# A change to a kernel

A Trainium2 kernel in raw Bass. Each change is traced through the code before it is run; then its result is given, and at the end why.

## The inputs

The reference program's inputs, by name, type and shape:

~~~text
L0_attn_x: float32 [8, 512, 512]
L0_attn_W_DQ: float32 [128, 512]
L0_attn_W_UQ: float32 [2048, 128]
L0_attn_W_QR: float32 [1024, 128]
L0_attn_W_DKV: float32 [128, 512]
L0_attn_W_UK: float32 [2048, 128]
L0_attn_W_UV: float32 [2048, 128]
L0_attn_W_KR: float32 [64, 512]
L0_attn_W_O: float32 [512, 2048]
L0_ffn_gate_w: float32 [8, 512]
L0_ffn_W: float32 [512, 512]
L0_ffn_atoms: float32 [64, 4096]
L0_ffn_expert_atom_weights: float32 [8, 64]
L0_ffn_importance: float32 [8, 4096]
L0_ffn_mask_idx: int32 [4096]
L0_c: float32 [8, 512]
L0_wmod: float32 [512, 3072]
~~~

## The kernel

This version passes the check below. Parts that the changes do not touch are left out, as marked.

~~~python
from contextlib import ExitStack
import concourse.bass as bass
from concourse import mybir
F32 = mybir.dt.float32
F32R = mybir.dt.float32r
I32 = mybir.dt.int32
U32 = mybir.dt.uint32
ALU = mybir.AluOpType
ACT = mybir.ActivationFunctionType
AX = mybir.AxisListType
B, S, D = 8, 512, 512
H, DH, DR, L = 16, 128, 64, 128
P = 128
NT = S // P
KT = D // P
E, NS, NA = 8, 4096, 64
ST = NS // P
# ... lines 18 to 30 left out
STEPS = 4
NEWTON = 3 + 3 * STEPS
def linker(eng, semaphore, base, apart=None):
    count = [0]
    def link(ins):
        count[0] += 1
        ins.then_inc(semaphore, 1)
        eng.wait_ge(semaphore, base + (count[0] + 1))
        if apart:
            apart(eng)
    return link
def build(nc, x, wd, wuq, wuk, wuv, wqr, wo, gate, w, atoms, eaw, imp, idx_col, idx_row, c, wmod, consts, out):
    ctx = ExitStack()
    with ctx:
# ... lines 45 to 50 left out
        x1_d = nc.dram_tensor("x1_d", [B * S, D], F32, kind="Internal").ap()
        table_d = nc.dram_tensor("table_d", [D * D + P, E], F32, kind="Internal").ap()
        arena = sb("arena", [P, 2 * KT * E * D], F32R)
        ew = arena[:, :].rearrange("p (s k e n) -> p s k e n", s=2, k=KT, e=E)
        cut = [0]
        def take(n):
            cut[0] += n
            assert cut[0] <= 2 * KT * E * D
            return arena[:, cut[0] - n:cut[0]]
        ow = take(2 * H * D).rearrange("p (s h n) -> p s h n", s=2, h=H)
# ... lines 61 to 68 left out
        wstage = prob[:, :, :, :].rearrange("p b s n -> p (b s n)")[:, 0:8 * P].rearrange("p (u s n) -> p u s n", u=2, s=4)
        hw = sb("hw", [P, 2, 4, P], F32R)
        wdr = sb("wdr", [P, 2, KT, 3, P], F32R)
# ... lines 72 to 75 left out
        cosin, bound = con[:, 0:S], con[:, S:2 * S]
        ident, fold, later = (con[:, 2 * S + n * P:2 * S + (n + 1) * P] for n in range(3))
        iota8, trash = con[:, 2 * S + 3 * P:2 * S + 3 * P + 8], con[:, 2 * S + 3 * P + 8:2 * S + 3 * P + 9]
        ones = con[:, 2 * S + 3 * P + 9:2 * S + 4 * P + 9]
# ... lines 80 to 90 stand in the diff
        esum = tmp[:, 2, :]
        eq = tmp[:, 2, :].rearrange("p (u a n) -> p u a n", u=2, a=2)
        wdraw = work[:, 0:KT * 3 * P].rearrange("p (k g n) -> p k g n", k=KT, g=3)
        wrows = small[:, 0:KT * D].rearrange("p (k n) -> p k n", k=KT)
        hT = small[:, 0:2 * KT * P].rearrange("p (u k n) -> p u k n", u=2, k=KT)
        grow = sb("grow", [P, D])
        cT = grow[:, 0:4 * KT * B].rearrange("p (a k b) -> p a k b", a=4, k=KT)
        went = grow[:, 4 * KT * B:4 * KT * B + ST * E].rearrange("p (t e) -> p t e", e=E)
        st6 = sb("st6", [P, NT, 6])
        mv = sb("mv", [P, NT, 2])
        rstd = sb("rstd", [P, NT])
        rl = sb("rl", [P, 2, NT])
        nr = sb("nr", [P, 3, NT])
        modT = sb("modT", [P, 4, KT, B])
        modb = sb("modb", [P, 4, KT])
        gate_sb = sb("gate_sb", [P, KT, E])
        went2 = sb("went2", [P, ST, E])
        wcur = sb("wcur", [P, 1, E])
        smx = sb("smx", [E, 3, NA])
        sms = sb("sms", [E, 4])
        smT = sb("smT", [NA, E])
        sidx = sb("sidx", [P, 4, ST], I32)
        sidf = sb("sidf", [P, 5, ST])
        dest = sb("dest", [P, ST], U32)
# ... lines 115 to 119 left out
        gt = sb("gt", [P, 2, 3, E])
        lg = sb("lg", [P, 2, E])
        atoms_sb = work[0:NA, 0:NS // 2]
        sig = clipped[:, 0:3 * ST * E].rearrange("p (a t e) -> p a t e", a=3, e=E)
        ps = ctx.enter_context(nc.psum_tensor("ps", [P, 8, S], F32))
        setA, setB = [ps[:, 3, 0:P], ps[:, 0, 0:P]], [ps[:, 4, :], ps[:, 1, :]]
        SC = [ps[:, 0, :], ps[:, 1, :], ps[:, 2, :]]
        QP, RP, VP = ps[:, 3, :], ps[:, 4, :], ps[:, 5, :]
        OP = [ps[:, 6, :], ps[:, 7, :]]
        LC = ps[:, 2, 2 * P:2 * P + NT]
        names = """con_in c_in wd_in wd_hi wd_lo g_in silu_e silu modT_mm modT_ev row_mm row_ev gates_out
# ... lines 131 to 142 stand in the diff
            eng.sem_inc(s["passed"], 1)
        w_slot = [sem(f"head_w_in{n}") for n in range(2)]
        mod_slot = [sem(f"mod_in{n}") for n in range(2)]
        raw_slot = [sem(f"raw_in{n}") for n in range(2)]
        set_slot = [sem(f"set_out{n}") for n in range(2)]
        tab_slot = [sem(f"tab_in{n}") for n in range(4)]
        x_slot = [sem(f"xt_in{n}") for n in range(NT)]
        y_slot = [sem(f"y_out{n}") for n in range(NT)]
        block = ctx.enter_context(nc.Block())
        x_t = x.rearrange("(b t p) d -> b p t d", t=NT, p=P)
        x1_t = x1_d.rearrange("(b t p) d -> b p t d", t=NT, p=P)
        x1_tile = x1_d.rearrange("(n p) d -> n p d", p=P)
# ... lines 155 to 157 left out
        wo_t = wo.rearrange("(h d) n -> h d n", d=DH)
        table_k = table_d[0:D * D, :].rearrange("(k p r) e -> k p (r e)", k=KT, p=P)
        table_quarter = table_d[0:D * D, :].rearrange("(k p f r) e -> k f p r e", k=KT, p=P, f=4)
        xt = [xres[:, n, :] for n in range(NT)]
# ... lines 162 to 169 stand in the diff
            for name in counters:
                sp.sem_inc(s[name], 1 + free.get(name, 0))
            for stored in y_slot + set_slot:
                sp.sem_inc(stored, 1)
# ... lines 174 to 190 left out
            sp.dma_start(wdraw, wd.rearrange("(k p) g n -> p k g n", p=P)).then_inc(s["wd_in"], 16)
            def head_raw(h, u):
                for n, src in enumerate((wuq_t, wuk_t, wuv_t)):
                    sp.dma_start(rawf[:, u, n * L:(n + 1) * L], src[h]).then_inc(raw_slot[u], 16)
                sp.dma_start(rawf[:, u, 3 * L:3 * L + D], wo_t[h]).then_inc(raw_slot[u], 16)
                sp.dma_start(rawf[:, u, 3 * L + D:4 * L + D], wqr[h]).then_inc(raw_slot[u], 16)
            def store_head(h, u):
                need(sp, "set_hi", h * 3 + 6)
                need(sp, "set_lo", h * 3 + 6)
                sp.dma_start(head_w[h], wstage[:, u].bitcast(F32)).then_inc(set_slot[u], 16)
# ... lines 201 to 206 stand in the diff
                for u in range(2):
                    store_head(m * 2 + u, u)
                    head_raw(m * 2 + (u + 2), u)
            for u in range(2):
# ... lines 211 to 213 left out
            sp.wait_ge(s["gates_out"], 16)
            need(sp, "wd_lo", 1)
            for slot in range(2):
                sp.dma_start(hw[:, slot].bitcast(F32), head_w[slot]).then_inc(w_slot[slot], 16)
            def next_weights(used, head, slot):
                need(sp, "qr_mm", used)
                sp.dma_start(hw[:, slot].bitcast(F32), head_w[head]).then_inc(w_slot[slot], 16)
            def load_tokens(b):
                sp.dma_start(xin, x_t[b]).then_inc(s["x_in"], 16)
            def load_residual(b):
# ... lines 224 to 230 stand in the diff
                with sp.Fori(0, (H - 6) // 2) as m:
                    for j in range(2):
# ... lines 233 to 239 stand in the diff
            need(sp, "tr", KT)
            load_tokens(1)
            def batch(b, more):
                weights_of_batch(b)
                need(sp, "tr", b * KT + 2 * KT)
                if more:
                    load_tokens(b + 2)
# ... lines 247 to 249 left out
                if more:
                    apart(sp)
                load_residual(b + 1)
            with sp.Fori(0, B - 2) as b:
# ... lines 254 to 272 stand in the diff
                if more:
                    sp.dma_start(xt[n], x1_tile[t + NT]).then_inc(x_slot[n], 16)
            with sp.Fori(0, B - 1) as b:
                need(sp, "y", b * NT)
                sp.dma_start(grow[:, :], gates_d[b, D:2 * D].partition_broadcast(P)).then_inc(s["gb_in"], 16)
                for n in range(NT):
                    outputs(b, b * NT + n, n, True)
            sp.dma_start(grow[:, :], gates_d[B - 1, D:2 * D].partition_broadcast(P)).then_inc(s["gb_in"], 16)
            for n in range(NT):
                outputs(B - 1, (B - 1) * NT + n, n, False)
            for n in range(NT):
                sp.wait_ge(y_slot[n], 16 * B + 1)
        @block.gpsimd
        def _(pool):
# ... lines 287 to 298 stand in the diff
                need(pool, "cur", n * 2 + 2)
                apart(pool)
                pool.indirect_dma_start(table_d, bass.IndirectOffsetOnAxis(ap=dcur[:, 0:1], axis=0), wcur[:, 0, :], None,
                                        compute_op=ALU.add).then_inc(s["scat"], 16)
# ... lines 303 to 309 stand in the diff
                for t in some:
                    need(pool, "o_add", b * (H * NT) + (H - 1) * NT + (t + 2))
# ... lines 312 to 321 stand in the diff
                link = linker(pool, s["newton"], b * (4 * STEPS), apart)
                for n in range(STEPS):
                    link(pool.tensor_tensor(a, y, y, ALU.mult))
                    link(pool.tensor_tensor(a, a, v, ALU.mult))
                    link(pool.tensor_scalar(a, a, -0.5, 1.5, ALU.mult, ALU.add))
                    link(pool.tensor_tensor(y if n < STEPS - 1 else rstd[:, :], a, y, ALU.mult))
            def sum_first(h):
                need(pool, "lcol", h)
                need(pool, "e32", h * 3 + 1)
                apart(pool)
                pool.tensor_copy(esum[:, 0:P], expo[:, 0:P]).then_inc(s["esum_step"], 1)
            def sum_rest(h):
                need(pool, "e32", h * 3 + 2)
                pool.tensor_tensor(esum[:, P:S], expo[:, P:S], expo[:, S:2 * S - P], ALU.add).then_inc(s["esum_step"], 1)
                need(pool, "esum_step", h * 3 + 2)
                pool.tensor_tensor(esum[:, 3 * P:S], esum[:, 3 * P:S], expo[:, 2 * S - P:2 * S], ALU.add).then_inc(s["esum_step"], 1)
                need(pool, "esum_step", h * 3 + 3)
                need(pool, "e32", h * 3 + 3)
                pool.tensor_tensor(esum[:, 2 * P:S], esum[:, 2 * P:S], expo[:, 2 * S:PCOLS], ALU.add).then_inc(s["esum"], 1)
            def step(h, parity, q=True):
                if q:
                    low_rope(h + 1, 1 - parity)
                sum_first(h)
                sum_rest(h)
            def heads(b, tokens):
                with pool.Fori(0, SCAT_B - 1) as m:
# ... lines 348 to 352 left out
                if tokens is not None:
# ... lines 354 to 356 left out
                scattered(b * SCAT_B + (SCAT_B - 1))
            def first_heads(h, b):
                for n in range(2):
                    low_rope(h + (n + 1), 1 - n)
# ... lines 361 to 367 stand in the diff
            with pool.Fori(0, B - 1) as b:
                heads(b, b + 1)
# ... lines 370 to 376 stand in the diff
                act.activation(dst, src, ACT.Copy).then_inc(s[done], 1)
            need(act, "sm", 1)
            act.activation(smx[:, 1, :], smx[:, 0, :], ACT.Exp, bias=sms[:, 0:1], accum_out=sms[:, 1:2]).then_inc(s["sm_e"], 1)
            act.wait_ge(s["imp_in"], 16)
# ... lines 381 to 385 left out
            for k in range(KT):
                act.dma_start(table_k[k].rearrange("p (r n) -> p r n", n=S // 2),
                              zeros.rearrange("p (r n) -> p r n", r=1).broadcast_to([P, 2 * E, S // 2])).then_inc(s["zero_out"], 16)
            act.dma_start(table_d[D * D:D * D + P, :], zeros[:, 0:E]).then_inc(s["zero_out"], 16)
            act.wait_ge(s["wd_in"], 16)
            copy(wdr[:, 0], wdraw, "wd_hi")
            with act.Fori(0, H // 2) as m:
                for u in range(2):
                    act.wait_ge(raw_slot[u], m * 80 + 80)
                    act.wait_ge(set_slot[u], m * 16 + 1)
                    copy(wstage[:, u, 2, :], rawf[:, u, 3 * L + D:4 * L + D], "set_hi")
                    need(act, "setA", m * 2 + (u + 1))
                    copy(wstage[:, u, 0, :], setA[u], "set_hi")
                    need(act, "setB", m * 2 + (u + 1))
                    act.activation(ow[:, 0, m * 2 + u, :], setB[u], ACT.Copy).then_inc(s["set_hi"], 1)
            def high_query(head, parity):
                need(act, "q_mm", head + 1)
                copy(qs[:, parity, 0, :], QP, "q_hi")
                need(act, "qr_t", head + 1)
                copy(qs[:, parity, 2, :], qrot, "qr_hi")
            def exps(head, parity, g):
                cols = slice(GOFF[g], GOFF[g] + GCOLS[g])
                need(act, "s_clip", head * 3 + (g + 1))
                act.activation(prob[:, parity, 0, cols], clipped[:, cols], ACT.Exp, scale=SCALE).then_inc(s["e_hi"], 1)
                need(act, "e_hi", head * 3 + (g + 1))
                act.activation(expo[:, cols], clipped[:, cols], ACT.Exp, scale=SCALE).then_inc(s["e32"], 1)
# ... lines 412 to 414 left out
            def high_token(b, k):
# ... lines 416 to 421 left out
                act.activation(h1t[k % 2], [QP, RP][k % 2], ACT.Identity,
                               bias=modb[:, 0, k:k + 1], scale=modb[:, 1, k:k + 1]).then_inc(s["h1_ev"], 1)
                need(act, "h1_ev", b * KT + (k + 1))
                copy(h1r[:, 0, k, :], h1t[k % 2], "h1_hi")
            def latents(b, h):
# ... lines 427 to 432 left out
                copy(ck32, RP, "ck32")
                if h is not None:
# ... lines 435 to 437 left out
                copy(kr[:, 0, :], SC[1], "kr_hi")
                need(act, "ckt_mm", b + 1)
                act.activation(ck[:, 0, :, :], SC[2].rearrange("p (t n) -> p t n", t=NT), ACT.Copy).then_inc(s["ckt_hi"], 1)
            def step(h, parity, q=True, v=True, e=True, tokens=None):
                if q:
                    high_query(h + 1, 1 - parity)
                for g in range(3):
                    if e:
                        exps(h, parity, g)
                    if tokens is not None:
                        high_token(tokens, g)
                if tokens is not None:
                    high_token(tokens, 3)
                if v:
                    high_attn(h - 1, 1 - parity)
            def heads(b, tokens):
                step(b * H + 1, 1)
                with act.Fori(1, NPAIR - 1) as p:
                    h = b * H + p * 2
                    step(h, 0)
                    step(h + 1, 1)
                step(b * H + (H - 2), 0)
# ... lines 460 to 465 stand in the diff
                heads(b, b + 1)
                latents(b + 1, b * H + H)
                step(b * H + H, 0, v=False)
            heads(B - 1, None)
            high_attn(B * H - 1, 1)
            with act.Fori(0, KT) as k:
                for n in range(4):
                    need(act, "ew_f", k * 4 + (n + 1))
                    act.activation(ew[:, 0, k, :, n * QD:(n + 1) * QD], tab[n].rearrange("p n e -> p e n"),
                                   ACT.Copy).then_inc(s["ew_hi"], 1)
            def modulate(t, u):
                need(act, "tr2", t + 1)
                for k in range(KT):
                    act.activation(hT[:, u, k, :], ps[:, 6, k * P:(k + 1) * P], ACT.Identity,
                                   bias=modb[:, 2, k:k + 1], scale=modb[:, 3, k:k + 1]).then_inc(s["h_ev"], 1)
# ... lines 481 to 484 left out
            need(act, "modb2", 1)
            modulate(0, 0)
            with act.Fori(0, B - 1) as b:
                for n in range(1, NT):
                    modulate(b * NT + n, n % 2)
                need(act, "modb2", b + 2)
# ... lines 491 to 494 left out
        def _(pe):
# ... lines 496 to 501 left out
            pe.transpose(VP[0:NA, 0:E], smx[:, 2, :], ident[0:E, 0:E]).then_inc(s["sm_tr"], 1)
# ... lines 503 to 511 left out
            for m in range(ST // 2):
                for u in range(2):
                    need(pe, "eq", m * 2 + (u + 1))
                    pe.matmul(SC[1 + u][:, m * E:(m + 1) * E], eq[:, u, 0, :], went[:, m * 2 + u, :], start=True, stop=True).then_inc(s["eq_mm"], 1)
# ... lines 516 to 529 left out
            with pe.Fori(0, H // 2) as m:
                for u in range(2):
# ... lines 532 to 534 left out
                    pe.matmul(setA[u], rawf[:, u, 0:L], rawf[:, u, L:2 * L], start=True, stop=True).then_inc(s["setA"], 1)
                    pe.matmul(setB[u], rawf[:, u, 2 * L:3 * L], rawf[:, u, 3 * L:3 * L + D], start=True, stop=True).then_inc(s["setB"], 1)
# ... lines 537 to 540 left out
            def queries(head, parity, nw):
                pe.wait_ge(w_slot[parity], nw * 16 + 16)
                need(pe, "q_hi", head)
                need(pe, "q_lo", head)
                split3(QP, lambda i: hw[:, parity, i, :], lambda i: cq[:, i, :]).then_inc(s["q_mm"], 1)
                need(pe, "qr_t", head)
                split3(RP, lambda i: hw[:, parity, 2 + i, :], lambda i: cq[:, i, :]).then_inc(s["qr_mm"], 1)
            def scores(head, parity, g):
# ... lines 549 to 554 left out
                for i, c0 in GROUPS[g]:
# ... lines 556 to 558 left out
                    split3(o, lambda k: ckT[:, k, keys], lambda k: qs[:, parity, k, i * P:S], last=False)
                    mm = split3(o, lambda k: kr[:, k, keys], lambda k: qs[:, parity, 2 + k, i * P:S], first=False)
                mm.then_inc(s["s_mm"], 1)
            def values(head, parity):
                need(pe, "a_lo", head)
                for n, (g, i, c0) in enumerate(PE_ORDER):
                    if n != 2:
                        need(pe, "e_lo", head * 3 + (g + 1))
                    cols = slice(GOFF[g] + c0, GOFF[g] + c0 + S - i * P)
                    mm = split3(VP[:, i * P:S], lambda k: ck[:, k, i, :], lambda k: prob[:, parity, k, cols], first=(n == 0), last=(n == 3))
                mm.then_inc(s["pv_mm"], 1)
            def columns_of_sums(head):
                need(pe, "esum", head + 1)
                need(pe, "rl", head)
                need(pe, "s_clip", head * 3 + 3)
                for t in range(NT):
                    mm = pe.matmul(LC[:, t:t + 1], esum[:, t * P:(t + 1) * P], ones[:, 0:1], start=True, stop=True)
                mm.then_inc(s["lcol"], 1)
            def project(head, j, place, t):
                if t == 0:
                    need(pe, "a_lo", head + 1)
                need(pe, "o_add", head * NT + t)
                split3(OP[t % 2], lambda k: attn[:, j, k, t * P:(t + 1) * P], lambda k: ow[:, k, place, :]).then_inc(s["o_mm"], 1)
            def transpose_tokens(b, k):
                need(pe, "norm", b * NT + NT)
                if k >= 2:
                    need(pe, "h1_ev", b * KT + (k - 1))
# ... lines 586 to 593 stand in the diff
                def out(t):
                    if h is not None:
# ... lines 596 to 612 stand in the diff
                queries(b * H, 0, b * NPAIR)
                need(pe, "kr_t", b + 1)
                pe.matmul(SC[1], fold, krot, start=True, stop=True).then_inc(s["kr_fold"], 1)
                need(pe, "ck32", b + 1)
                if h is not None:
                    need(pe, "rl", h)
                for t in range(NT):
                    mm = pe.transpose(SC[2][:, t * P:(t + 1) * P], ck32[:, t * P:(t + 1) * P], ident)
                mm.then_inc(s["ckt_mm"], 1)
            def step(h, parity, nw=None, v=None, o=None, sc=True, tokens=None, first=None):
                if nw is not None:
                    queries(h + 1, 1 - parity, nw)
                if first is not None:
                    need(pe, "kr_lo", first + 1)
                    need(pe, "ckt_lo", first + 1)
                if v:
                    columns_of_sums(v[0])
                for g in range(3):
                    if sc:
                        scores(h, parity, g)
                    if tokens is not None:
# ... lines 634 to 636 left out
                if tokens is not None:
# ... lines 638 to 681 left out
            def experts(t, u, some):
                for e in some:
                    need(pe, "e_acc", t * E + (e + 1))
                    for k in range(KT):
                        mm = split3(ps[:, e % 4, :], lambda i: hTr[:, u, i, k, :], lambda i: ew[:, i, k, e, :],
                                    first=(k == 0), last=(k == KT - 1))
# ... lines 688 to 704 left out
        def _(dve):
# ... lines 706 to 711 left out
            V.tensor_scalar(sms[:, 0:1], sms[:, 2:3], -1.0, None, ALU.mult).then_inc(s["sm"], 1)
            need(dve, "sm_e", 1)
            link(V.reciprocal(sms[:, 3:4], sms[:, 1:2]))
            V.tensor_scalar(smx[:, 2, :], smx[:, 1, :], sms[:, 3:4], None, ALU.mult).then_inc(s["sm"], 1)
            need(dve, "sm_tr", 1)
            V.tensor_copy(smT[:, :], VP[0:NA, 0:E]).then_inc(s["smT_ev"], 1)
# ... lines 718 to 721 left out
            V.tensor_tensor(went[:, :, :].rearrange("p t e -> p (t e)"), SC[0][:, 0:ST * E], sig[:, 1, :, :].rearrange("p t e -> p (t e)"), ALU.mult).then_inc(s["ent"], 1)
# ... lines 723 to 725 left out
            V.tensor_tensor(cT[:, 3, :, :], cT[:, 0, :, :], cT[:, 1, :, :], ALU.mult).then_inc(s["silu"], 1)
# ... lines 727 to 733 left out
            with dve.Fori(0, ST // 2) as m:
                need(dve, "eq_mm", m * 2)
                need(dve, "later", m * 2)
                for u in range(2):
# ... lines 738 to 740 left out
                    V.scalar_tensor_tensor(out=eq[:, u, 1, :], in0=here, scalar=col, in1=later, op0=ALU.is_equal, op1=ALU.mult,
                                           accum_out=sidf[:, 2, bass.ds(m * 2 + u, 1)]).then_inc(s["later"], 1)
            need(dve, "later", ST)
            need(dve, "eq_mm", ST)
            w2 = went2[:, :, :].rearrange("p (m u) e -> p u m e", u=2)
            for u in range(2):
                link(V.tensor_copy(w2[:, u], SC[1 + u][:, 0:ST // 2 * E].rearrange("p (m e) -> p m e", e=E)))
            link(V.tensor_scalar(sidf[:, 3, :], sidf[:, 2, :], 0.0, None, ALU.is_gt))
            link(V.tensor_scalar(sidf[:, 2, :], sidf[:, 0, :], trash, None, ALU.subtract))
            link(V.tensor_tensor(sidf[:, 4, :], sidf[:, 2, :], sidf[:, 3, :], ALU.mult))
            link(V.tensor_tensor(sidf[:, 3, :], sidf[:, 0, :], sidf[:, 4, :], ALU.subtract))
# ... lines 752 to 754 left out
            for n in range(4):
                link(V.tensor_scalar(modT[:, n], mt[:, n], 1.0 if n % 2 else 0.0, None, ALU.add))
            for n, bank in enumerate((QP, RP)):
                row, aux = mrow[:, n * D:(n + 1) * D], mrow2[:, n * D:(n + 1) * D]
                link(V.tensor_scalar(row, bank[0:B, :], 0.0, 2.0, ALU.is_ge, ALU.mult))
# ... lines 760 to 776 stand in the diff
                for step in range(STEPS):
                    link(V.scalar_tensor_tensor(out=a, in0=y, scalar=-0.5, in1=y, op0=ALU.mult, op1=ALU.mult))
                    link(V.tensor_tensor(a, a, v, ALU.mult))
                    link(V.scalar_tensor_tensor(out=y if step < STEPS - 1 else rstd[:, t0:t0 + n], in0=a, scalar=1.5, in1=y,
                                                op0=ALU.add, op1=ALU.mult))
            def first_root(link, t0, n, done):
                v = nr[:, 0, t0:t0 + n]
                bits = nr.bitcast(I32)
                link(V.tensor_scalar(v, mv[:, t0:t0 + n, 1], EPS, None, ALU.add))
                link(V.tensor_scalar(bits[:, 2, t0:t0 + n], bits[:, 0, t0:t0 + n], 1, None, ALU.logical_shift_right))
                ins = V.tensor_scalar(bits[:, 1, t0:t0 + n], bits[:, 2, t0:t0 + n], -1.0, float(0x5F3759DF), ALU.mult, ALU.add)
                if done:
                    ins.then_inc(s[done], 1)
                else:
                    link(ins)
            def rotate(head):
                need(dve, "qr_mm", head + 1)
                need(dve, "qr_lo", head)
                V.tensor_tensor(qrot, RP, cosin, ALU.mult).then_inc(s["qr_t"], 1)
            def low_query(head, parity):
                need(dve, "q_hi", head + 1)
                V.tensor_tensor(qs[:, parity, 1, :], QP, qs[:, parity, 0, :].bitcast(F32), ALU.subtract).then_inc(s["q_lo"], 1)
            def clip(head, g):
                need(dve, "s_mm", head * 3 + (g + 1))
                need(dve, "e_lo", head * 3)
                need(dve, "esum", head)
                for i, c0 in GROUPS[g]:
                    n = S - i * P
                    ins = V.scalar_tensor_tensor(out=clipped[:, GOFF[g] + c0:GOFF[g] + c0 + n], in0=SC[g][:, c0:c0 + n], scalar=-CLIP,
                                                 in1=bound[:, 0:n], op0=ALU.max, op1=ALU.min)
                ins.then_inc(s["s_clip"], 1)
            def low_prob(head, parity, g):
                cols = slice(GOFF[g], GOFF[g] + GCOLS[g])
                need(dve, "e32", head * 3 + (g + 1))
                V.tensor_tensor(prob[:, parity, 1, cols], expo[:, cols], prob[:, parity, 0, cols].bitcast(F32), ALU.subtract).then_inc(s["e_lo"], 1)
            def low_attn(head, j):
                need(dve, "a_hi", head + 1)
                V.tensor_tensor(attn[:, j, 1, :], VP, attn[:, j, 0, :].bitcast(F32), ALU.subtract).then_inc(s["a_lo"], 1)
# ... lines 815 to 824 stand in the diff
                V.tensor_copy(modb[:, :, :], modT[:, :, :, b]).then_inc(s["modb"], 1)
                dve.wait_ge(s["x_in"], b * 16 + 16)
                for t in range(NT):
                    V.bn_stats(st6[:, t, :], xin[:, t, :]).then_inc(s["bn"], 1)
            def deviation_of(b):
                link = linker(dve, s["ch1"], b * K1, apart)
                need(dve, "bn", b * NT + NT)
                apart(dve)
                for t in range(NT):
                    V.bn_aggr(mv[:, t, :], st6[:, t, :]).then_inc(s["bn_aggr"], 1)
                need(dve, "bn_aggr", b * NT + NT)
                first_root(link, 0, NT, "root")
            def normalise(b):
                need(dve, "newton", (b + 1) * (4 * STEPS))
                for t in range(NT):
                    V.tensor_scalar(xin[:, t, :], xin[:, t, :], mv[:, t, 0:1], rstd[:, t:t + 1], ALU.subtract, ALU.mult).then_inc(s["norm"], 1)
            def low_token(b, k):
                need(dve, "h1_hi", b * KT + (k + 1))
                V.tensor_tensor(h1r[:, 1, k, :], h1t[k % 2], h1r[:, 0, k, :].bitcast(F32), ALU.subtract).then_inc(s["h1_lo"], 1)
            def latents(b, h):
                def out(t):
                    if h is not None:
                        add_out(h - 2, 0, t)
                if h is not None:
                    need(dve, "o_add", (h - 2) * NT + 1)
                    inverse_sums(h - 1, 1)
                need(dve, "cq_hi", b + 1)
                V.tensor_tensor(cq[:, 1, :], QP, cq[:, 0, :].bitcast(F32), ALU.subtract).then_inc(s["cq_lo"], 1)
                out(0)
                need(dve, "ck32", b + 1)
                V.tensor_tensor(ckT[:, 1, :], RP, ckT[:, 0, :].bitcast(F32), ALU.subtract).then_inc(s["ck_lo"], 1)
                out(1)
                if h is not None:
                    low_attn(h - 1, 1)
                out(2)
                need(dve, "kr_mm", b + 1)
                V.tensor_tensor(krot, SC[0], cosin, ALU.mult).then_inc(s["kr_t"], 1)
# ... lines 862 to 865 left out
                V.tensor_tensor(kr[:, 1, :], SC[1], kr[:, 0, :].bitcast(F32), ALU.subtract).then_inc(s["kr_lo"], 1)
                need(dve, "ckt_hi", b + 1)
                V.tensor_tensor(ck[:, 1].rearrange("p t n -> p (t n)"), SC[2], ck[:, 0].bitcast(F32).rearrange("p t n -> p (t n)"), ALU.subtract).then_inc(s["ckt_lo"], 1)
            def step(h, parity, q=True, sc=True, v=None, o=None, tokens=None, norm=None, first=None, ready=None):
                if q:
                    rotate(h + 1)
                    low_query(h + 1, 1 - parity)
                if ready is not None:
                    deviation_of(ready)
                if v and o:
                    need(dve, "o_add", o[0] * NT + 1)
                if v:
                    inverse_sums(*v)
# ... lines 879 to 890 stand in the diff
                    low_prob(h, parity, 0)
# ... lines 892 to 903 stand in the diff
                    low_prob(h, parity, 2)
                if norm is not None:
                    normalise(norm)
                if v:
                    low_attn(*v)
            def heads(b, tokens):
                h = b * H
                step(h + 1, 1, v=(h, 0))
                if tokens is not None:
                    statistics_of(tokens)
                step(h + 2, 0, v=(h + 1, 1), o=(h, 0), first=b, ready=tokens)
                step(h + 3, 1, v=(h + 2, 0), o=(h + 1, 1))
                with dve.Fori(2, NPAIR - 1) as p:
                    h = b * H + p * 2
                    step(h, 0, v=(h - 1, 1), o=(h - 2, 0))
                    step(h + 1, 1, v=(h, 0), o=(h - 1, 1))
                h = b * H + (H - 2)
# ... lines 921 to 929 stand in the diff
            latents(0, None)
            step(0, 0)
            with dve.Fori(0, B - 1) as b:
                heads(b, b + 1)
                h = b * H + H
                latents(b + 1, h)
                step(h, 0, o=(h - 1, 1))
            heads(B - 1, None)
# ... lines 938 to 943 stand in the diff
                    dve.wait_ge(tab_slot[n], k * 16 + 16)
                    wr = wrows[:, k, n * QD:(n + 1) * QD].rearrange("p (n e) -> p n e", e=1).broadcast_to([P, QD, E])
                    V.tensor_tensor(tab[n], tab[n], wr, ALU.add).then_inc(s["ew_f"], 1)
                def low_weights(n):
                    need(dve, "ew_hi", k * 4 + (n + 1))
                    high, low = (ew[:, i, k, :, n * QD:(n + 1) * QD] for i in range(2))
                    V.tensor_tensor(low, tab[n].rearrange("p n e -> p e n"), high.bitcast(F32), ALU.subtract).then_inc(s["ew_lo"], 1)
                add_dense(0)
                for n in range(4):
# ... lines 953 to 970 stand in the diff
            def top_two(t, u):
                link = chain(t, 2 + NEWTON)
                need(dve, "lg_mm", t + 1)
                link(V.tensor_scalar(lg[:, u, :], ps[:, 7, 0:E], 50.0, -50.0, ALU.min, ALU.max))
                link(V.max(top[:, u, :], lg[:, u, :]))
                V.tensor_scalar(gw[:, u, 0:1], top[:, u, 1:2], top[:, u, 0:1], None, ALU.subtract).then_inc(s["lg_d"], 1)
                link(V.max_index(topi[:, u, :], top[:, u, :], lg[:, u, :]))
                link(V.tensor_copy(topf[:, u, :], topi[:, u, :]))
            def gates_of(t, u):
                link = chain(t, 6 + NEWTON)
# ... lines 981 to 983 left out
                link(V.tensor_tensor(gw[:, u, 4:5], gw[:, u, 1:2], gw[:, u, 3:4], ALU.mult))
                link(V.tensor_scalar(gt[:, u, 0, :], iota8, topf[:, u, 0:1], gw[:, u, 3:4], ALU.is_equal, ALU.mult))
                link(V.tensor_scalar(gt[:, u, 1, :], iota8, topf[:, u, 1:2], gw[:, u, 4:5], ALU.is_equal, ALU.mult))
                V.tensor_tensor(gt[:, u, 2, :], gt[:, u, 0, :], gt[:, u, 1, :], ALU.add).then_inc(s["gates"], 1)
            def add_experts(t, u, some):
                for e in some:
                    need(dve, "e_mm", t * E + (e + 1))
                    if e == 0:
                        need(dve, "gates", t + 1)
                        V.tensor_scalar(accE[u], ps[:, 0, :], gt[:, u, 2, 0:1], None, ALU.mult).then_inc(s["e_acc"], 1)
                    else:
                        need(dve, "e_acc", t * E + (e + 4))
                        V.scalar_tensor_tensor(out=accE[u], in0=ps[:, e % 4, :], scalar=gt[:, u, 2, e:e + 1], in1=accE[u],
                                               op0=ALU.mult, op1=ALU.add).then_inc(s["e_acc"], 1)
            def token_tile(b, n, b_next, more):
                t, u = b * NT + n, n % 2
                n_next = (n + 1) % NT
                if more:
# ... lines 1002 to 1007 stand in the diff
                add_experts(t, u, range(5, 6))
                if more:
                    top_two(t + 1, 1 - u)
                add_experts(t, u, range(6, 7))
                if more:
                    gates_of(t + 1, 1 - u)
                add_experts(t, u, range(7, E))
                need(dve, "e_acc", t * E + (E + 4))
                if n == 0:
                    dve.wait_ge(s["gb_in"], b * 16 + 16)
                    if not isinstance(b, int):
                        apart(dve)
# ... lines 1020 to 1027 stand in the diff
            with dve.Fori(0, B - 1) as b:
                for n in range(NT):
                    token_tile(b, n, b if n < NT - 1 else b + 1, True)
            for n in range(NT):
                token_tile(B - 1, n, B - 1, n < NT - 1)
def kernel(**inputs):
# ... lines 1034 to 1053 left out
    tail[:, 3 * P + 8] = D * D + np.arange(P)
# ... lines 1055 to 1074 left out
~~~

## The check

Each version is built for the chip and then run in the instruction-level simulator with its race detector on. The run must end, and the outputs must be finite and agree with the reference within bounds. A version can fail by a data race, a semaphore race, a deadlock, NaN or inf, wrong values, a read of memory that it has not written, or a refusal by the build. The simulator fills memory that was never written with NaN and refuses most reads of bytes that still belong to an earlier tile.

## Change 1, to the kernel above

~~~diff
--- before.py
+++ after.py
@@ -80,11 +80,11 @@
         work = sb("work", [P, 3 * NT * D])
         xres, xin, acc = (work[:, n * NT * D:(n + 1) * NT * D].rearrange("p (t n) -> p t n", t=NT) for n in range(3))
         rows = work[:, NT * D:3 * NT * D].bitcast(I32)
-        rawf = work[:, NT * D:2 * NT * D].rearrange("p (u n) -> p u n", u=2)
-        mrow, mrow2 = work[0:B, 2 * NT * D:2 * NT * D + 2 * D], work[0:B, 2 * NT * D + 2 * D:3 * NT * D]
+        rawf = work[:, 2 * NT * D:3 * NT * D].rearrange("p (u n) -> p u n", u=2)
         small = sb("small", [P, PCOLS + 3 * S])
         clipped, tmp = small[:, 0:PCOLS], small[:, PCOLS:PCOLS + 3 * S].rearrange("p (n s) -> p n s", s=S)
         expo = clipped
+        mrow, mrow2 = small[0:B, 0:2 * D], small[0:B, 2 * D:4 * D]
         ck32, krot = small[:, 0:S], small[:, S:2 * S]
         qrot, h1t, zeros = tmp[:, 0, :], [tmp[:, 0, :], tmp[:, 1, :]], tmp[:, 1, S // 2:]
         wmb = [a.rearrange("p (k n) -> p k n", k=KT) for a in (work[:, 0:NT * D], small[:, 0:NT * D])]
@@ -131,12 +131,12 @@
              setA setB set_hi set_lo
             eaw_in at_in at_mm imp_in imp_e sm_e sm sm_tr smT_ev ent idx_in rows_in eq eq_mm dest zero_set zero_out scat cur later
             x_in xr_in ga_in modb bn bn_aggr root newton norm tr h1_ev h1_hi h1_lo cq_mm ck_mm kr_mm cq_hi cq_lo ck_hi ck32 ck_lo ckt_mm ckt_hi ckt_lo kr_t kr_fold kr_hi kr_lo
-            q_mm qr_mm q_hi q_lo qr_t qr_hi qr_lo s_mm s_clip e32 e_hi e_lo pv_mm esum esum_step lcol rl a_hi a_lo o_mm o_add acc0 x1g x1 x1_out
+            q_mm qr_mm q_hi q_lo qr_t qr_hi qr_lo s_mm s_clip e32 e_hi e_lo pv_mm esum esum_step lcol rl a_hi a_lo o_mm o_add x1g x1 x1_out
             ch0 ch1 ch2 w_in ew_f ew_hi ew_lo gb_in modb2 xnorm2 tr2 h_ev h_hi h_lo lg_mm lg_d lg_e gates
             passed gated e_mm e_acc y ones_r""".split()
         s = {n: sem(n) for n in names}
         counters = [n for n in names if not n.endswith(("_in", "_out")) and n not in ("scat", "passed")]
-        free = {"e_acc": 4, "o_add": 1, "ew_lo": 4, "set_hi": 3, "set_lo": 3}
+        free = {"e_acc": 4, "o_add": 1, "x1": NT, "ew_lo": 4, "set_hi": 3, "set_lo": 3}
         def need(eng, name, n):
             eng.wait_ge(s[name], n + 1)
         def apart(eng):
@@ -162,8 +162,8 @@
         yt = [xin[:, n, :] for n in range(NT)]
         xnt, accE = [acc[:, n, :] for n in range(2)], [acc[:, 2 + n, :] for n in range(2)]
         QD = D // 4
-        tab = [work[:, n * QD * E:(n + 1) * QD * E].rearrange("p (n e) -> p n e", e=E) for n in range(4)]
-        w_half = w.rearrange("(k p) n -> p k n", p=P)
+        tab = [work[:, (n + 2) * QD * E:(n + 3) * QD * E].rearrange("p (n e) -> p n e", e=E) for n in range(4)]
+        w_rows = w.rearrange("(k p) n -> p k n", p=P)
         @block.sync
         def _(sp):
             sp.dma_start(con[:, :], consts).then_inc(s["con_in"], 16)
@@ -201,6 +201,7 @@
             need(sp, "dest", 1)
             for u in range(2):
                 head_raw(u, u)
+            sp.dma_start(xin, x_t[0]).then_inc(s["x_in"], 16)
             need(sp, "row_ev", 2)
             sp.dma_start(gates_d, mrow).then_inc(s["gates_out"], 16)
             with sp.Fori(0, H // 2 - 1) as m:
@@ -224,7 +225,7 @@
                 sp.dma_start(xres, x_t[b]).then_inc(s["xr_in"], 16)
                 sp.dma_start(grow[:, :], gates_d[b, 0:D].partition_broadcast(P)).then_inc(s["ga_in"], 16)
             def store_x1(b):
-                need(sp, "x1", b * NT + NT)
+                need(sp, "x1", b * NT + 2 * NT)
                 sp.dma_start(x1_t[b], xres).then_inc(s["x1_out"], 16)
                 sp.wait_ge(s["x1_out"], b * 16 + 16)
             def weights_of_batch(b):
@@ -233,7 +234,6 @@
                         next_weights(b * H + m * 2 + (4 + j), m * 2 + (5 + j), 1 - j)
                 for j in range(3):
                     next_weights(b * H + (H - 2 + j), (H - 1 + j) % H, 1 - j % 2)
-            load_tokens(0)
             load_residual(0)
             for j in range(3):
                 next_weights(1 + j, 2 + j, j % 2)
@@ -254,19 +254,26 @@
                 batch(b, True)
             batch(B - 2, False)
             weights_of_batch(B - 1)
+            def table_piece(k, n):
+                sp.dma_start(tab[n], table_quarter[k, n]).then_inc(tab_slot[n], 16)
+            sp.wait_ge(s["scat"], 16 * ST)
+            need(sp, "tr", B * KT)
+            for n in range(2):
+                table_piece(0, n)
+            need(sp, "x1", B * NT + NT)
+            sp.dma_start(wrows, w_rows).then_inc(s["w_in"], 16)
+            for n in range(2, 4):
+                table_piece(0, n)
             store_x1(B - 1)
             for slot in range(2):
                 sp.wait_ge(w_slot[slot], 16 * (B * NPAIR + 1))
-            sp.dma_start(wrows, w_half).then_inc(s["w_in"], 16)
-            sp.wait_ge(s["scat"], 16 * ST)
-            sp.wait_ge(s["x1_out"], B * 16)
-            with sp.Fori(0, KT) as k:
+            for n in range(NT):
+                sp.dma_start(xt[n], x1_tile[n]).then_inc(x_slot[n], 16)
+            with sp.Fori(1, KT) as k:
                 for n in range(4):
                     need(sp, "ew_lo", k * 4 + (n + 1))
-                    sp.dma_start(tab[n], table_quarter[k, n]).then_inc(tab_slot[n], 16)
+                    table_piece(k, n)
             need(sp, "ew_lo", KT * 4 + 4)
-            for n in range(NT):
-                sp.dma_start(xt[n], x1_tile[n]).then_inc(x_slot[n], 16)
             def outputs(b, t, n, more):
                 need(sp, "y", t + 1)
                 sp.dma_start(out_tile[t], yt[n]).then_inc(y_slot[n], 16)
@@ -287,12 +294,9 @@
             pool.memset(zeros, 0.0).then_inc(s["zero_set"], 1)
             pool.wait_ge(s["zero_out"], 16 * (KT + 1))
             need(pool, "dest", 1)
-            pool.wait_ge(s["gates_out"], 16)
             def low_rope(head, parity):
                 need(pool, "qr_hi", head + 1)
                 pool.tensor_tensor(qs[:, parity, 3, :], qrot, qs[:, parity, 2, :].bitcast(F32), ALU.subtract).then_inc(s["qr_lo"], 1)
-            for t in range(NT):
-                pool.memset(acc[:, t, :], 0.0).then_inc(s["acc0"], 1)
             def scatter(n):
                 pool.tensor_copy(dcur[:, :], dest[:, bass.ds(n, 1)]).then_inc(s["cur"], 1)
                 pool.tensor_copy(wcur[:, 0, :], went2[:, bass.ds(n, 1), :]).then_inc(s["cur"], 1)
@@ -303,7 +307,7 @@
             def scattered(n):
                 pool.wait_ge(s["scat"], n * 16 + 16)
                 apart(pool)
-            def residual(b, some, more):
+            def residual(b, some):
                 if some[0] == 0:
                     pool.wait_ge(s["ga_in"], b * 16 + 16)
                     pool.wait_ge(s["xr_in"], b * 16 + 16)
@@ -312,10 +316,6 @@
                     pool.tensor_tensor(acc[:, t, :], acc[:, t, :], grow[:, :], ALU.mult).then_inc(s["x1g"], 1)
                     need(pool, "x1g", b * NT + (t + 1))
                     pool.tensor_tensor(xres[:, t, :], xres[:, t, :], acc[:, t, :], ALU.add).then_inc(s["x1"], 1)
-                    if more:
-                        need(pool, "x1", b * NT + (t + 1))
-                        apart(pool)
-                        pool.memset(acc[:, t, :], 0.0).then_inc(s["acc0"], 1)
             def newton(b):
                 v, y, a = (nr[:, k, :] for k in range(3))
                 need(pool, "root", b + 1)
@@ -361,7 +361,7 @@
                     sum_first(h + n)
                     sum_rest(h + n)
                     if b is not None:
-                        residual(b, (n * 2, n * 2 + 1), True)
+                        residual(b, (n * 2, n * 2 + 1))
             newton(0)
             low_rope(0, 0)
             first_heads(0, None)
@@ -370,7 +370,7 @@
                 low_rope(b * H + H, 0)
                 first_heads(b * H + H, b)
             heads(B - 1, None)
-            residual(B - 1, range(NT), False)
+            residual(B - 1, range(NT))
         @block.scalar
         def _(act):
             def copy(dst, src, done):
@@ -460,6 +460,7 @@
                 step(b * H + (H - 1), 1, q=False, tokens=tokens)
             for k in range(KT):
                 high_token(0, k)
+            act.wait_ge(s["gates_out"], 16)
             latents(0, None)
             step(0, 0, v=False)
             with act.Fori(0, B - 1) as b:
@@ -586,8 +587,10 @@
                 for t in range(NT):
                     mm = pe.transpose([QP, RP][k % 2][:, t * P:(t + 1) * P], xin[:, t, k * P:(k + 1) * P], ident)
                 mm.then_inc(s["tr"], 1)
-            def down(bank, g, done):
+            def down(b, bank, g, done):
                 for k in range(KT):
+                    if g == 0:
+                        need(pe, "h1_lo", b * KT + (k + 1))
                     mm = split3(bank, lambda i: wdr[:, i, k, g, :], lambda i: h1r[:, i, k, :], first=(k == 0), last=(k == KT - 1))
                 mm.then_inc(s[done], 1)
             def latents(b, h):
@@ -596,17 +599,16 @@
                         project(h - 2, 0, H - 2, t)
                 if h is not None:
                     columns_of_sums(h - 1)
-                need(pe, "h1_lo", b * KT + KT)
-                down(QP, 0, "cq_mm")
+                down(b, QP, 0, "cq_mm")
                 out(0)
-                down(RP, 1, "ck_mm")
+                down(b, RP, 1, "ck_mm")
                 out(1)
                 if h is not None:
                     values(h - 1, 1)
                 out(2)
                 if h is not None:
                     need(pe, "s_clip", h * 3)
-                down(SC[0], 2, "kr_mm")
+                down(b, SC[0], 2, "kr_mm")
                 out(3)
                 need(pe, "cq_lo", b + 1)
                 need(pe, "ck_lo", b + 1)
@@ -760,17 +762,6 @@
                 link(V.tensor_scalar(row, row, 1.0, None, ALU.subtract))
                 link(V.tensor_tensor(aux, bank[0:B, :], row, ALU.mult))
                 V.scalar_tensor_tensor(out=row, in0=aux, scalar=0.25, in1=row, op0=ALU.max, op1=ALU.mult).then_inc(s["row_ev"], 1)
-            need(dve, "wd_hi", 1)
-            V.tensor_tensor(wdr[:, 1].rearrange("p k g n -> p (k g n)"), wdraw.rearrange("p k g n -> p (k g n)"), wdr[:, 0].bitcast(F32).rearrange("p k g n -> p (k g n)"), ALU.subtract).then_inc(s["wd_lo"], 1)
-            with dve.Fori(0, H // 2) as m:
-                for u in range(2):
-                    h = m * 2 + u
-                    need(dve, "set_hi", h * 3 + 4)
-                    V.tensor_tensor(wstage[:, u, 3, :], rawf[:, u, 3 * L + D:4 * L + D], wstage[:, u, 2, :].bitcast(F32), ALU.subtract).then_inc(s["set_lo"], 1)
-                    need(dve, "set_hi", h * 3 + 5)
-                    V.tensor_tensor(wstage[:, u, 1, :], setA[u], wstage[:, u, 0, :].bitcast(F32), ALU.subtract).then_inc(s["set_lo"], 1)
-                    need(dve, "set_hi", h * 3 + 6)
-                    V.tensor_tensor(ow[:, 1, h, :], setB[u], ow[:, 0, h, :].bitcast(F32), ALU.subtract).then_inc(s["set_lo"], 1)
             def inverse_root(link, t0, n):
                 v, y, a = (nr[:, k, t0:t0 + n] for k in range(3))
                 first_root(link, t0, n, None)
@@ -815,10 +806,14 @@
             def inverse_sums(head, parity):
                 need(dve, "lcol", head + 1)
                 V.reciprocal(rl[:, parity, :], LC).then_inc(s["rl"], 1)
-            def add_out(head, parity, t):
+            def add_out(head, parity, t, first=None):
                 need(dve, "o_mm", head * NT + (t + 1))
                 if t == 0:
                     need(dve, "rl", head + 1)
+                if first is not None:
+                    need(dve, "x1", first * NT + (t + 1))
+                    V.tensor_scalar(acc[:, t, :], OP[t % 2], rl[:, parity, t:t + 1], None, ALU.mult).then_inc(s["o_add"], 1)
+                    return
                 V.scalar_tensor_tensor(out=acc[:, t, :], in0=OP[t % 2], scalar=rl[:, parity, t:t + 1], in1=acc[:, t, :],
                                        op0=ALU.mult, op1=ALU.add).then_inc(s["o_add"], 1)
             def statistics_of(b):
@@ -879,12 +874,8 @@
                 for g in range(3):
                     if sc:
                         clip(h, g)
-                    if first is not None:
-                        need(dve, "acc0", first * NT + (g + 1))
-                        if not isinstance(first, int):
-                            apart(dve)
                     if o:
-                        add_out(*o, g)
+                        add_out(*o, g, first)
                     if tokens is not None and g:
                         low_token(tokens, g - 1)
                 if sc:
@@ -892,12 +883,8 @@
                     low_prob(h, parity, 1)
                 if tokens is not None:
                     low_token(tokens, 2)
-                if first is not None:
-                    need(dve, "acc0", first * NT + NT)
-                    if not isinstance(first, int):
-                        apart(dve)
                 if o:
-                    add_out(*o, 3)
+                    add_out(*o, 3, first)
                 if tokens is not None:
                     low_token(tokens, 3)
                 if sc:
@@ -921,9 +908,20 @@
                 step(h, 0, v=(h - 1, 1), o=(h - 2, 0), norm=tokens)
                 step(h + 1, 1, q=False, v=(h, 0), o=(h - 1, 1), tokens=tokens)
             K1 = 2
-            dve.wait_ge(s["zero_out"], 16 * (KT + 1))
             statistics_of(0)
             deviation_of(0)
+            need(dve, "wd_hi", 1)
+            V.tensor_tensor(wdr[:, 1].rearrange("p k g n -> p (k g n)"), wdraw.rearrange("p k g n -> p (k g n)"), wdr[:, 0].bitcast(F32).rearrange("p k g n -> p (k g n)"), ALU.subtract).then_inc(s["wd_lo"], 1)
+            with dve.Fori(0, H // 2) as m:
+                for u in range(2):
+                    h = m * 2 + u
+                    need(dve, "set_hi", h * 3 + 4)
+                    V.tensor_tensor(wstage[:, u, 3, :], rawf[:, u, 3 * L + D:4 * L + D], wstage[:, u, 2, :].bitcast(F32), ALU.subtract).then_inc(s["set_lo"], 1)
+                    need(dve, "set_hi", h * 3 + 5)
+                    V.tensor_tensor(wstage[:, u, 1, :], setA[u], wstage[:, u, 0, :].bitcast(F32), ALU.subtract).then_inc(s["set_lo"], 1)
+                    need(dve, "set_hi", h * 3 + 6)
+                    V.tensor_tensor(ow[:, 1, h, :], setB[u], ow[:, 0, h, :].bitcast(F32), ALU.subtract).then_inc(s["set_lo"], 1)
+            dve.wait_ge(s["zero_out"], 16 * (KT + 1))
             normalise(0)
             for k in range(KT):
                 low_token(0, k)
@@ -938,6 +936,22 @@
             h = B * H
             step(None, 0, q=False, sc=False, v=(h - 1, 1), o=(h - 2, 0))
             step(None, 1, q=False, sc=False, o=(h - 1, 1))
+            K2 = 11 + NEWTON
+            def chain(t, start):
+                link = linker(dve, s["ch2"], t * K2 + start, apart)
+                return link
+            def statistics(b, t, n):
+                u = n % 2
+                link = chain(t, 0)
+                dve.wait_ge(x_slot[n], b * 16 + 16)
+                link(V.bn_stats(st6[:, u, :], xt[n]))
+                link(V.bn_aggr(mv[:, u, :], st6[:, u, :]))
+                inverse_root(link, u, 1)
+            def scale_tokens(t, n):
+                u = n % 2
+                V.tensor_scalar(xnt[u], xt[n], mv[:, u, 0:1], rstd[:, u:u + 1], ALU.subtract, ALU.mult).then_inc(s["xnorm2"], 1)
+            V.tensor_copy(modb[:, :, :], modT[:, :, :, 0]).then_inc(s["modb2"], 1)
+            statistics(0, 0, 0)
             dve.wait_ge(s["w_in"], 16)
             with dve.Fori(0, KT) as k:
                 def add_dense(n):
@@ -953,18 +967,6 @@
                     if n < 3:
                         add_dense(n + 1)
                     low_weights(n)
-            K2 = 11 + NEWTON
-            def chain(t, start):
-                link = linker(dve, s["ch2"], t * K2 + start, apart)
-                return link
-            def statistics(b, t, n):
-                u = n % 2
-                link = chain(t, 0)
-                dve.wait_ge(x_slot[n], b * 16 + 16)
-                link(V.bn_stats(st6[:, u, :], xt[n]))
-                link(V.bn_aggr(mv[:, u, :], st6[:, u, :]))
-                inverse_root(link, u, 1)
-                V.tensor_scalar(xnt[u], xt[n], mv[:, u, 0:1], rstd[:, u:u + 1], ALU.subtract, ALU.mult).then_inc(s["xnorm2"], 1)
             def low_tokens(t, u):
                 need(dve, "h_hi", t + 1)
                 V.tensor_tensor(hTr[:, u, 1], hT[:, u], hTr[:, u, 0].bitcast(F32), ALU.subtract).then_inc(s["h_lo"], 1)
@@ -1002,6 +1004,7 @@
                     if n_next == 0:
                         V.tensor_copy(modb[:, :, :], modT[:, :, :, b_next]).then_inc(s["modb2"], 1)
                     statistics(b_next, t + 1, n_next)
+                    scale_tokens(t + 1, n_next)
                 add_experts(t, u, range(0, 5))
                 if more:
                     low_tokens(t + 1, 1 - u)
@@ -1020,8 +1023,7 @@
                 linker(dve, s["gated"], t, apart)(V.tensor_tensor(accE[u], accE[u], grow[:, :], ALU.mult))
                 dve.wait_ge(y_slot[n], b * 16 + 1)
                 V.tensor_tensor(yt[n], accE[u], xt[n], ALU.add).then_inc(s["y"], 1)
-            V.tensor_copy(modb[:, :, :], modT[:, :, :, 0]).then_inc(s["modb2"], 1)
-            statistics(0, 0, 0)
+            scale_tokens(0, 0)
             low_tokens(0, 0)
             top_two(0, 0)
             gates_of(0, 0)
~~~

### Trace

1. The diff in order, with NT*D = 2048 and PCOLS taken as 512+384+256+128 = 1280 (its definition is left out).
- `rawf` moves from work[2048:4096] (xin) to work[4096:6144] (acc). `mrow`, `mrow2` move to small[0:8, 0:1024] and [1024:2048].
- Semaphore `acc0` goes. `x1` gets `free` NT.
- `tab` moves to work[2048:6144]. `w_half` is renamed `w_rows`.
- SP loads xin for batch 0 early. `store_x1` waits 2*NT. The tail's table, `wrows` and `xt` loads are reordered.
- Pool loses the `gates_out` wait and the acc memsets.
- ACT gains a `gates_out` wait before `latents(0, None)`.
- PE's `down` takes `b` and waits on `h1_lo` per k for g == 0. The single wait for KT goes.
- DVE: the `wd_lo`/set loop moves behind `deviation_of(0)`, `add_out` gets `first`, and `statistics`/`scale_tokens` are split and hoisted.

2. Does the moved `mrow` collide in `small`? `zeros` is tmp[:,1,256:], that is small[2048:2304], outside both rows. `wmb[1]` is small[0:2048]. Lines 752 to 754 are left out, and no wait for the row matmuls stands inside the printed row loop, so the point where they are awaited is unseen. `gates_d` reads small[0:8, 0:1024] by DMA. The next writers there are ACT's `copy(ck32, RP, "ck32")`, now behind `act.wait_ge(s["gates_out"], 16)`, and DVE's krot, behind `need(dve, "ck32", b + 1)`. `h1t` covers small[1280:2304], which meets only `mrow2`. That is DVE scratch, finished before `norm` and so before any transpose. The printed lines close this.

3. Is xin free for the early load? `rows` covers work[2048:6144], and `need(sp, "dest", 1)` stands before both `head_raw` and the new DMA. `rawf` has left xin. DVE waits `x_in` ≥ 16; the second load waits for `tr`. Closed.

4. Does the DVE reorder deadlock? `statistics_of(0)` needs only x_in, issued before SP's head loop. The root increment lets Pool run `newton(0)` on nr and rstd, which the set loop does not touch. `normalise(0)` still follows the set loop and the `zero_out` wait, so PE's transposes into banks 3 and 4 stay after the last `setA`/`setB` read. Closed.

5. `x1` starts at 1+4 = 5. Batch 0: `need(dve, "x1", t+1)` waits for 2, 3, 4, 5, so it passes. Batch 1, t=0: it waits for 6, so one residual has finished, token 0 of batch 0. Batch 7, t=3: it waits for 33, so 28 increments, all of batch 6. `store_x1(b)` waits 4b+9, that is 4b+4 increments; the last wait of 37 means 32. The first write of acc is now the multiply by rl, so no memset is needed. `rawf` in acc was last read before `set_lo` ended, ahead on DVE. Closed.

6. PE's `down`. The old line `need(pe, "h1_lo", b * KT + KT)` made all four tokens' slices complete before the first matmul into QP. The new wait at k=0 is `need(pe, "h1_lo", b * KT + 1)`: value b*4+2, one increment of this batch. What does QP (bank 3) hold at that moment?
   - `transpose_tokens` writes `[QP, RP][k % 2]`: k=0 to QP, k=1 to RP, k=2 to QP, k=3 to RP.
   - Before writing, k=2 needs `h1_ev` count b*4+1 and k=3 needs count b*4+2. So when PE leaves the transposes, only the reads of k=0 and k=1 are certain.
   - ACT's `high_token(b, 2)` reads QP into `h1t[0]`, and `high_token(b, 3)` reads RP.

7. Does the new wait cover ACT's read of QP for k=2? `h1_lo` count b*4+1 says that DVE ran `low_token(b, 0)`, which waits only `h1_hi` for k=0. It says nothing of `h1_ev` 3. In batch 0, `latents(0, None)` goes with h = None straight into `down(b, QP, 0, "cq_mm")`. Its k=0 `split3` has `first=True` and writes all 512 columns of bank 3. ACT's activation for k=2 reuses `h1t[0]`, which `low_token(0, 0)` reads. If the left-out lines 416 to 421 guard that reuse, ACT becomes free to read QP at the very increment that releases PE.

8. Could another wait hold PE back? The k=1 wait comes after the k=0 matmuls. `h1_lo` for k=2 would imply the read, but it is waited for only after bank 3 has been overwritten. For later batches, `columns_of_sums(h - 1)` waits on `esum`, `rl` and `s_clip`, none of which states that `h1_ev` for k=2 has been reached. The calls in lines 638 to 681 are left out. On the printed lines, PE's write to bank 3 and ACT's read of it have no order. The page "PSUM — Partial Sum Buffer" of the Trainium skill says that a TensorE write and a ScalarE access to one bank and quadrant at once are a collision that hardware does not arbitrate. Here the transposed tokens of k=2 can also be lost.

9. The RP side: `down(b, RP, 1, "ck_mm")` comes after the g=0 loop, which has waited for all four `h1_lo`. Those imply `h1_ev` for k=3, so that bank is safe. The fault sits in QP alone.

10. The tail. `table_piece(0, 0..1)` writes xin after `tr` count 32 and all scatters. Pieces 2 and 3 write acc, and `wrows` writes small, after `x1` count 32. `xt` loads follow the `x1_out` wait in `store_x1`. For k=1, n=0 the `ew_lo` wait is 6 from a start of 5, so `tab[0]` has been read once. The hoisted `statistics(0, 0, 0)` writes only st6, mv, nr and rstd. `scale_tokens(0, 0)` writes acc only after the table loop. Closed.

11. Weighing: the moves of `mrow`, `rawf` and `tab` and the `x1` counts close. The per-k wait in `down` leaves bank 3 written by PE while ACT's read for k=2 is unordered, first met in batch 0 before any score is made. Wrong values could follow, but the unordered pair is met first. The forecast is a data race on PSUM bank 3.

Verdict before the run: it fails with a data race (chance of passing: 5 in 100).

### Result

The version failed with a data race.

~~~text
PsumBankConflict: PSUM bank conflict (core 0): PE WRITE(ps) and the earlier Activation READ(ps) both use PSUM bank 3, partitions 0-31, and nothing orders them: the earlier instruction is Activation instruction #62 and engine PE is only synchronized with Activation instructions through #60.
Prior Instruction I-1352 : ACT Activation wait:S[h1_lo]>=2 out=[dt.float32@small_set+1280:[[2816, 128], [1, 512]]] in=[dt.float32@ps_set+1536:[[4096, 128], [1, 512]], dt.float32@modb_set+2:[[16, 128], [1, 1]], dt.float32@modb_set+6:[[16, 128], [1, 1]], 0] func=ActivationFunctionType.Identity  update:S[h1_ev]++1
Current Instruction I-2170 :  PE Matmult wait:S[h1_lo]>=2 out=[dt.float32@ps_set+1536:[[4096, 128], [1, 512]]] in=[dt.float32r@h1r_set:[[4096, 128], [1, 512]], dt.float32r@wdr_set:[[3072, 128], [1, 128]]] start_tensor_calc=True stop_tensor_calc=False tile_size=(128, 128) tile_position=(0, 0) 
~~~

## Trying a fix

Steps 6 and 7 found it: Activation #62, I-1352, reads bank 3, writes small_set+1280, `h1t[0]`, takes modb_set+2 and waits for `h1_lo` >= 2, so it is token k=2; PE's I-2170 waits for the same `h1_lo` >= 2, and PE is only synchronized with Activation through #60. PE needs `h1_ev` for k=2.

~~~diff
--- before.py
+++ after.py
@@ -589,4 +589,6 @@
                 mm.then_inc(s["tr"], 1)
             def down(b, bank, g, done):
+                if g == 0:
+                    need(pe, "h1_ev", b * KT + (KT - 1))
                 for k in range(KT):
                     if g == 0:
~~~

`h1_ev` starts at 1 and gains KT per batch, so the new wait for b * 4 + 4 passes once k=2 has been read from QP. ACT needs the finished transposes and earlier `h1_lo` increments, and nothing that PE does after this wait, so no cycle forms. The per-k `h1_lo` waits stay, and they cover RP. The remaining risk lies later: the unconditional waits in `add_out` inside the loop, the early table loads, or a left-out line. Chance of passing: 79 in 100.

The patched version failed with a data race.

~~~text
RaceCondition: Single-core race (core 0)
WRITE(work) without proper synchronization with prior op READ(work) which is DVE instruction #2318, but this WRITE is only synchronized with DVE instructions through #2317.
Prior Instruction I-6021 : DVE TensorTensor out=[dt.float32r@arena_set:R[DVE_tmp_6032][[32768, 128], [512, 8], [1, 128]]] in=[dt.float32@work_set+4096:[[6144, 128], [1, 8], [8, 128]], dt.float32@arena_set:R[DVE_tmp_6026][[32768, 128], [512, 8], [1, 128]]] op=AluOpType.subtract  update:S[ew_lo]++1
[cut]
~~~

### A second try, on top of the first

The first fault is gone; one that it hid shows. I-6021 is DVE #2318, a `low_weights(2)` reading `tab[2]` at work_set+4096. The message is cut before the writer's line; likely it is `scale_tokens(0, 0)`, whose output `xnt[0]` starts there. The order fits: in the last pass `add_dense(3)` is #2317, `low_weights(2)` #2318, then `low_weights(3)`, whose `ew_hi` wait reaches back through `ew_f` only to #2317. The change moved `tab` onto acc and took the linked `statistics(0, 0, 0)` from between loop and scaling, so no wait covers DVE's own reads. SP's reloads count correctly. The write needs all 16 `ew_lo` increments, value 21. A wait before `scale_tokens(0, 0)` keeps the hoist and also covers `accE` over `tab[3]`.

~~~diff
--- before.py
+++ after.py
@@ -1026,4 +1026,5 @@
                 dve.wait_ge(y_slot[n], b * 16 + 1)
                 V.tensor_tensor(yt[n], accE[u], xt[n], ALU.add).then_inc(s["y"], 1)
+            need(dve, "ew_lo", KT * 4 + 4)
             scale_tokens(0, 0)
             low_tokens(0, 0)
~~~

`ew_lo` starts at 5 and gains 16, so the wait for 21 passes exactly when the last `low_weights(3)` has completed; SP already waits for the same value. All increments precede the wait on DVE, so it cannot deadlock, and every read of `tab` is then ordered before the writes to `xnt` and `accE`. The risk left is a further fault in the token loop, whose later tiles keep their linked statistics before scaling. Chance of passing: 88 in 100.

The patched version passed the check.

The run confirms both waits together, though not on a chip; the `ew_lo` hunk was never run alone. The `h1_ev` wait cures the bank 3 fault. The `ew_lo` wait answers the second report; on DVE's in-order queue `low_weights(3)` already stands between `low_weights(2)` and the write, so on a chip this wait may do no more than quiet the check. The writer's line was cut from that message, so `scale_tokens(0, 0)` is inferred from the address and the order, and the pass agrees with it. PE's first `down` matmul gives up its overlap with ACT's k=2 activation, while the waits per slice stay. "So no wait covers DVE's own reads" is too wide: the `ew_hi` waits cover the earlier ones, and only the last pass's `low_weights(2)` and `low_weights(3)` are left open. "The write needs all 16 `ew_lo` increments" is one too many: the write to `xnt[0]` in `tab[2]` needs 15, value 20, and the sixteenth stands for the last read of `tab[3]`, where `accE` is written later. The reading of `transpose_tokens` and `tab` uses printed lines.

## Why change 1 failed

The first deciding rule, that two engines may not touch one PSUM bank and quadrant unordered, is in the first message and on the PSUM page. The removed `need(pe, "h1_lo", b * KT + KT)` had protected bank 3, since four `h1_lo` increments imply all four reads.

The second rule is that the check also asks for a completed wait that covers the read, or an explicit drain, between a compute instruction's read and the same engine's later write to the same bytes; program order alone did not satisfy it. Before the change, `tab` lay in xres and xin, outside acc; `statistics(0, 0, 0)` also stood after the table loop, and its `x_slot` wait followed SP's wait for all of `ew_lo`.

On a chip the overlap in bank 3 would be harmful: the PSUM page gives an unarbitrated collision with wrong read data, and a PE write that lands first destroys the k=2 tokens. No chip was run.

The trace in hindsight. Steps 6 to 8 decided the first fault: the QP/RP alternation, the count of one `h1_lo` increment, and ACT's k=2 read left unordered. The first message names that pair, in batch 0 as forecast.

Step 7 rested on left-out lines: "If the left-out lines 416 to 421 guard that reuse". The message settles this, since ACT's read waits for the same count as PE's write. Step 1's PCOLS of 1280 is settled too, by the output address of `h1t[0]`. Step 8's remark on later batches leaned on unprinted calls, and the failing version stopped in batch 0. Step 2's row loop also leaned on unseen lines.

Step 10 closed the tail too quickly. Its "`scale_tokens(0, 0)` writes acc only after the table loop" rests on DVE's program order alone. That write falls in `tab[2]`, which `low_weights(2)` reads. With `statistics(0, 0, 0)` hoisted and the `xt` loads issued earlier, its `x_slot` wait no longer implies that `ew_lo` is complete. Step 11 repeats the error where it says that the move of `tab` closes. The first try's run showed this second race once the first was gone.

To carry over. When one wait for a whole group is split into a wait per slice, list every other slice whose PSUM bank the first write overwrites, and check that the smaller count, or another wait before that write, still implies that their readers have finished. When a step that waits is hoisted out from between a read and a write, find which wait still orders the two, even on one engine.
